# A change to a kernel

A Trainium2 kernel in raw Bass for eight cores. Each change is traced through the code before it is run; then its result is given, and at the end why.

## The inputs

From the reference program:

~~~python
kernel_name = 'mk_seq_preln_d1_jaxref_1024_51de8e'
def setup_inputs(seed: int = 0):
    np.random.seed(seed)
    _w = jnp.asarray
    def _L0_attn_setup():
        import jax, jax.numpy as jnp
        import numpy as np
        B, T, D = (1, 2048, 1024)
        H = 16
        HD = D // H
        WINDOW = 128
        NEG = -10000000000.0
        def _mask(t):
            i = jnp.arange(t)[:, None]
            j = jnp.arange(t)[None, :]
            return ((j <= i) & (j >= i - WINDOW)).astype(jnp.float32)
        def _genetic_fitness(g):
            t = g.shape[2]
            dot = jnp.einsum('bhid,bhjd->bhij', g, g)
            nrm = jnp.linalg.norm(g, axis=-1)
            corr = dot / (nrm[..., :, None] * nrm[..., None, :] + 1e-08)
            corr = jnp.nan_to_num(corr, nan=0.0, posinf=1.0, neginf=-1.0)
            m = _mask(t)[None, None]
            corr = corr * m
            corr = (corr + 1.0) / 2.0
            gene_means = jnp.mean(corr, axis=3)
            denom = gene_means + 0.5
            sum_inv = jnp.sum(1.0 / denom, axis=2, keepdims=True)
            gene_fitness = 1.0 / (denom * sum_inv)
            weighted = corr * gene_fitness[..., None]
            masked = weighted * m + (1.0 - m) * NEG
            return jax.nn.softmax(masked, axis=-1)
        key = jax.random.key(seed)
        ks = jax.random.split(key, 7)
        s = 1.0 / np.sqrt(D)
        return {'x': jax.random.normal(ks[0], (B, T, D), jnp.float32), 'Wg': jax.random.normal(ks[1], (D, D), jnp.float32) * s, 'bg': jax.random.normal(ks[2], (D,), jnp.float32) * 0.01, 'Wv': jax.random.normal(ks[3], (D, D), jnp.float32) * s, 'bv': jax.random.normal(ks[4], (D,), jnp.float32) * 0.01, 'Wo': jax.random.normal(ks[5], (D, D), jnp.float32) * s, 'bo': jax.random.normal(ks[6], (D,), jnp.float32) * 0.01}
    _L0_attn_in = _L0_attn_setup()
    def _L0_ffn_setup():
        import jax, jax.numpy as jnp
        import numpy as np
        import math
        BETA = 0.9
        THRESHOLD = 1.0
        NUM_STEPS = 5
        ALPHA = 2.0
        @jax.custom_vjp
        def spike_fn(u):
            return (u > 0).astype(u.dtype)
        def _spike_fwd(u):
            return (spike_fn(u), u)
        def _spike_bwd(u, g):
            s = jnp.pi / 2.0 * ALPHA * u
            return (g * (ALPHA / 2.0) / (1.0 + s * s),)
        spike_fn.defvjp(_spike_fwd, _spike_bwd)
        key = jax.random.key(seed)
        k1, k2, k3 = jax.random.split(key, 3)
        n_embd = 1024
        x = jax.random.normal(k1, (4, 2048, n_embd), dtype=jnp.float32)
        W_fc = jax.random.normal(k2, (4 * n_embd, n_embd), dtype=jnp.float32) / math.sqrt(n_embd)
        W_proj = jax.random.normal(k3, (n_embd, 4 * n_embd), dtype=jnp.float32) / math.sqrt(4 * n_embd)
        return {'x': x, 'W_fc': W_fc, 'W_proj': W_proj}
    _L0_ffn_in = _L0_ffn_setup()
    _d = {
        "L0_attn_x": _L0_attn_in["x"],
        "L0_attn_Wg": _L0_attn_in["Wg"],
        "L0_attn_bg": _L0_attn_in["bg"],
        "L0_attn_Wv": _L0_attn_in["Wv"],
        "L0_attn_bv": _L0_attn_in["bv"],
        "L0_attn_Wo": _L0_attn_in["Wo"],
        "L0_attn_bo": _L0_attn_in["bo"],
        "L0_ffn_W_fc": _L0_ffn_in["W_fc"],
        "L0_ffn_W_proj": _L0_ffn_in["W_proj"],
    }
    _x0 = _d["L0_attn_x"]
    _d["L0_attn_x"] = jax.random.normal(jax.random.fold_in(jax.random.key(seed), 1), (8, 2048, 1024), dtype=_x0.dtype)
    del _x0
    return _d
~~~

## The kernel

This version passes the check below. Parts that the changes do not touch are left out, as marked.

~~~python
import contextlib
import numpy as np
import ml_dtypes
import concourse.bass as bass
import concourse.mybir as mybir
F32 = mybir.dt.float32
BF16 = mybir.dt.bfloat16
AF = mybir.ActivationFunctionType
ALU = mybir.AluOpType
AX = mybir.AxisListType.X
T, D, H, HD, FF = 2048, 1024, 16, 64, 4096
NT = T // 128
NC = D // 128
NF = FF // 128
BLK = 12288
NX = 7
ND = 32
BETA, THRESHOLD, NUM_STEPS = 0.9, 1.0, 5
CONST_VALS = [0.0, 1.0, 1e-8, 1e-5]
def spike_count(y):
    one, beta = np.float32(THRESHOLD), np.float32(BETA)
    mem, n = np.float32(0.0), 0
    for _ in range(NUM_STEPS):
        reset = np.float32(1.0) if mem - one > 0 else np.float32(0.0)
        mem = np.float32(np.float32(np.float32(beta * mem) + y) - reset * one)
        n += 1 if mem - one > 0 else 0
    return n
def spike_thresholds():
    found = []
    for k in range(1, NUM_STEPS + 1):
        lo, hi = 0, int(np.float32(4.0).view(np.int32))
        while hi - lo > 1:
            mid = (lo + hi) // 2
            if spike_count(np.int32(mid).view(np.float32)) >= k:
                hi = mid
            else:
                lo = mid
        found.append(float(np.int32(lo).view(np.float32)))
    return found
def build_core():
    nc = bass.Bass("TRN2", target_bir_lowering=False)
    xin = nc.dram_tensor("xin", [T, D], F32, kind="ExternalInput")
    wgT = nc.dram_tensor("wgT", [D, D], F32, kind="ExternalInput")
    wvT = nc.dram_tensor("wvT", [D, D], F32, kind="ExternalInput")
    woT = nc.dram_tensor("woT", [D, D], F32, kind="ExternalInput")
    wfcT = nc.dram_tensor("wfcT", [D, FF], F32, kind="ExternalInput")
    wprojT = nc.dram_tensor("wprojT", [FF, D], F32, kind="ExternalInput")
    bgo = nc.dram_tensor("bgo", [2, D], F32, kind="ExternalInput")
    bvp = nc.dram_tensor("bvp", [128, NC], F32, kind="ExternalInput")
    identb = nc.dram_tensor("identb", [128, 128], BF16, kind="ExternalInput")
    onesf = nc.dram_tensor("onesf", [128, 128], F32, kind="ExternalInput")
    onesb = nc.dram_tensor("onesb", [128, 64], BF16, kind="ExternalInput")
    w64 = nc.dram_tensor("w64", [128, 128], BF16, kind="ExternalInput")
    band = nc.dram_tensor("band", [128, 1024], BF16, kind="ExternalInput")
    constsI = nc.dram_tensor("constsI", [128, 4], F32, kind="ExternalInput")
    out = nc.dram_tensor("out", [T, D], F32, kind="ExternalOutput")
    x2d = nc.dram_tensor("x2d", [T, D], F32)
    xtd = nc.dram_tensor("xtd", [NT, 128, D], BF16)
    es = contextlib.ExitStack()
    def sem(name):
        return es.enter_context(nc.semaphore("sem_" + name))
    KB = 1024
    base = (nc.sbuf_base + 63) // 64 * 64
    def at(name, off, n, dt):
        return nc.alloc_sbuf_tensor_at(name, [128, n], dt, offset=base + off)
# ... lines 66 to 72 left out
    ssq = at("ssq", o + 256, 32, F32)
    rq = at("rq", o + 384, 32, F32)
# ... lines 75 to 83 left out
    band_sb = at("band_sb", o + 2784, 1024, BF16)
    w64_sb = at("w64_sb", 4864, 128, BF16)
    bandm = at("bandm", 5120, 256, BF16)
# ... lines 87 to 89 left out
    bgB = at("bgB", o + 2 * KB, 1024, F32)
# ... lines 91 to 99 left out
    wv_sb = at("wv_sb", o + 16 * KB, 8192, BF16)
    wfcA = at("wfcA", o, 4 * 4096, BF16)
    o += 32 * KB
    R1 = at("R1", o, 4 * BLK, BF16)
    wfcB = at("wfcB", o, 4 * 4096, BF16)
    bo_sb = at("bo_sb", o + 2 * (3 * BLK + 8192 + 2048), 1024, F32)
    wpA = at("wpA", o + 32 * KB, 8 * 1024, BF16)
    wpB = at("wpB", o + 48 * KB, 12 * 1024, BF16)
    hA = at("hA", o + 72 * KB, 24 * 512, BF16)
    o += 96 * KB
    w = o
    xa = [at(f"xa{i}", w + 4 * KB * i, 1024, F32) for i in range(2)]
    w += 8 * KB
    xn = [at(f"xn{i}", w + 2 * KB * i, 1024, BF16) for i in range(2)]
    w += 4 * KB
    xnT = [at(f"xnT{i if i < 2 else i + 2}", w + 2 * KB * i, 1024, BF16) for i in range(5)]
    xnT = xnT[:2] + xnTc + xnT[2:]
    w += 10 * KB
    g_sb = [at(f"g{i}", w + 4 * KB * i, 1024, F32) for i in range(2)]
    w += 8 * KB
    gsq = at("gsq", w, 1024, F32)
    w += 4 * KB
    ghat = [at(f"ghat{i}", w + 2 * KB * i, 1024, BF16) for i in range(3)]
    w += 6 * KB
    prod = at("prod", w, 1024, F32)
# ... lines 125 to 148 left out
    psT = [esb.enter_context(nc.psum_tensor(f"psT{i}", [128, 1024], BF16)) for i in range(2)]
    esb.close()
    ps = es.enter_context(nc.psum_tensor("ps", [128, 4096], F32))
    def bank(k, n=1):
        return ps[:, 512 * k:512 * (k + n)]
    SB = [6, 2]
    FB = [6, 7, 2, 3]
    YB = [4, 0]
    s_con, s_cst, s_bg, s_bo = sem("con"), sem("cst"), sem("bg"), sem("bo")
    s_bd = sem("bd")
    s_bm, s_bb = sem("bm"), sem("bb")
    s_wg = [sem("wg0"), sem("wg1")]
    s_wv = [sem("wv0"), sem("wv1")]
    s_wo, s_wfc = sem("wo"), sem("wfc")
    s_wp = [sem(f"wp{i}") for i in range(4)]
    s_x = [sem("x0"), sem("x1")]
    s_bn, s_mv, s_lv, s_rs, s_xn = sem("bn"), sem("mv"), sem("lv"), sem("rs"), sem("xn")
    s_trx, s_xT = sem("trx"), sem("xT")
    s_G, s_g, s_sq, s_ssq = sem("G"), sem("g"), sem("sq"), sem("ssq")
    s_nm, s_id, s_bs, s_li = sem("nm"), sem("id"), sem("bs"), sem("li")
    s_lq, s_rq, s_gh = sem("lq"), sem("rq"), sem("gh")
    s_W, s_pw, s_ge, s_inv = sem("W"), sem("pw"), sem("ge"), sem("inv")
    s_g2 = sem("g2")
    s_tg = [sem(f"tg{i}") for i in range(3)]
    s_tg2 = [sem(f"tg2{i}") for i in range(2)]
    s_V, s_vev, s_bvr = sem("V"), sem("vev"), sem("bvr")
    s_Vh, s_vh = sem("Vh"), sem("vh")
    s_is, s_sm, s_scl, s_cm, s_cv = sem("is"), sem("sm"), sem("scl"), sem("cm"), sem("cv")
# ... lines 177 to 192 left out
    CST = [(onesb_sb, onesb), (bvp_sb, bvp), (w64_sb, w64)]
    N_CST = 16 * (1 + len(CST))
    TH = spike_thresholds()
    def gT(t, c, r0, n=1):
        a = BLK * (t // 4) + 512 * c + 128 * (t % 4)
        return R1[r0:r0 + 64, a:a + 128 * n]
    def g2T(t, c, r0, n=1):
        a = BLK * (t // 4) + 4096 + 512 * c + 128 * (t % 4)
        return R1[r0:r0 + 64, a:a + 128 * n]
    def turned(t, second):
        a = BLK * (t // 4) + (4096 if second else 0)
        return R1[:, a:a + 4096].rearrange("p (c q) -> p c q", c=NC)[
            :, :, 128 * (t % 4):128 * (t % 4) + 128]
    def vtile(t):
        a = BLK * (t // 4) + 8192 + 1024 * (t % 4)
        return R1[:, a:a + 1024]
    def by_head(tensor, off, row):
        return bass.AP(tensor, off, [[row, 128], [1, H], [0, HD]])
    def heads(ap):
        return ap.rearrange("p (h d) -> p h d", h=H)
    def wfc(k, f):
        src, kk = (wfcA, k) if k < 4 else (wfcB, k - 4)
        return src[:, 4096 * kk + 128 * f:4096 * kk + 128 * f + 128]
    def wproj(f, nh):
        for src, f0, f1 in ((wpA, 0, 8), (wpB, 8, 20), (wpC, 20, 28), (wpD, 28, 32)):
            if f0 <= f < f1:
                return src[:, 1024 * (f - f0) + 512 * nh:1024 * (f - f0) + 512 * nh + 512]
    def hid(f):
        return hA[:, 512 * f:512 * f + 512] if f < 24 else hB[:, 512 * (f - 24):512 * (f - 23)]
    def scores(u):
        ap = bank(SB[u % 2], 2).rearrange("p (a k) -> p a k", a=2)
        return ap[:, :, 128:512] if u < 8 else ap
    def shares(tensor, u):
        ap = tensor[:].rearrange("p (a k) -> p a k", a=2)
        return ap[:, :, 128:512] if u < 8 else ap
    def gene_bank(t, nh):
        return 1 if (t, nh) == (1, 0) else 2 + nh
    def gene_count(t, nh):
        return {(0, 0): 1, (1, 0): 2, (0, 1): 3}.get((t, nh), 2 * t + nh + 1)
    def value_bank(v):
        return 4 if v < NT - 3 else 0
    def values_at(t):
        if t < 10:
            return [(v, nh) for v, nh in ((t - 4, 1), (t - 3, 0)) if v >= 0]
        return [(6, 1)] if t == 10 else [(t - 4, 0), (t - 4, 1)]
    def wait_turned(engine, t, second):
        if second:
            engine.wait_ge(s_tg2[t % 2], 16 * (t // 2 + 1))
        else:
            engine.wait_ge(s_tg[t % 3], 16 * (t // 3 + 1))
    NB = 2 * (NT - 1) + 9 + 1
    def o_chunk(d):
        return d - 5 if 0 <= d - 5 < 2 * NT else None
    def x2_chunk(d):
        return d - 6 if 0 <= d - 6 < 2 * NT else None
    def at_step(d, first):
        return (d - first) // 2 if d >= first and (d - first) % 2 == 0 and \
            (d - first) // 2 < NT else None
    def early_f(d):
        return [2 * (d - ND), 2 * (d - ND) + 1] if d >= ND else []
    N_EARLY = 2 * (NB - ND)
    def sync_program(sp):
        sp.dma_start(out=xa[0][:], in_=xin[0:128, :]).then_inc(s_x[0], 16)
        sp.dma_start(out=con_sb[:], in_=constsI[:]).then_inc(s_con, 16)
        sp.dma_start(out=ident_sb[:], in_=identb[:]).then_inc(s_id, 16)
        sp.dma_start(out=bgB[0:1, :], in_=bgo[0:1, :]).then_inc(s_bg, 16)
        sp.dma_start(out=onesf_sb[:], in_=onesf[:]).then_inc(s_bg, 16)
        sp.dma_start(out=xa[1][:], in_=xin[128:256, :]).then_inc(s_x[1], 16)
        sp.wait_ge(s_wg[1], 16)
        sp.wait_ge(s_xn, 1)
        sp.dma_start(out=xa[0][:], in_=xin[256:384, :]).then_inc(s_x[0], 16)
        sp.dma_start(out=band_sb[:, 0:256], in_=band[:, 0:256]).then_inc(s_bd, 16)
        for t in range(1, NT + 2):
            if t + 2 < NT:
                sp.wait_ge(s_xn, t + 1)
                sp.dma_start(out=xa[t % 2][:], in_=xin[128 * (t + 2):128 * (t + 3), :]
                             ).then_inc(s_x[t % 2], 16)
            if t == 6:
                sp.dma_start(out=band_sb[:, 256:1024], in_=band[:, 256:1024]).then_inc(s_cst, 16)
                for dst, src in CST:
                    sp.dma_start(out=dst[:], in_=src[:]).then_inc(s_cst, 16)
            if t == 8:
                sp.dma_start(out=bo_sb[:], in_=bass.AP(bgo, D, [[0, 128], [1, D]])
# ... lines 276 to 287 left out
        sp.dma_start_transpose(out=turned(NT - 1, True), in_=gh2[(NT - 1) % 2][:]
                               ).then_inc(s_tg2[(NT - 1) % 2], 16)
        def load_xr(tt):
            if tt >= 2:
                sp.wait_ge(s_x2, 2 * tt - 2)
            sp.dma_start(out=xr[tt % 2][:], in_=xin[128 * tt:128 * (tt + 1), :]
                         ).then_inc(s_xr[tt % 2], 16)
        def load_xT2(b):
            for i in range(2):
                sp.wait_ge(s_xst[i], 16 * 2 * b)
            if b >= 2:
                sp.wait_ge(s_F, NF * (b - 1))
            sp.dma_start(out=xT2[b % 2][:].rearrange("p (t k) -> p t k", t=4),
                         in_=xtd[4 * b:4 * b + 4, :, :].rearrange("t p k -> p t k")
                         ).then_inc(s_xT2[b], 16)
        def load_x2r(tt):
            if tt >= 2:
                sp.wait_ge(s_o, 2 * tt - 2)
            sp.wait_ge(s_x2st[tt % 2], 16 * (tt // 2 + 1))
            sp.dma_start(out=x2r[tt % 2][:], in_=x2d[128 * tt:128 * (tt + 1), :]
                         ).then_inc(s_x2r[tt % 2], 16)
        def store_xt(tt):
            sp.wait_ge(s_xt2, tt + 1)
            sp.dma_start(out=xtd[tt, :, :], in_=xt2[tt % 2][:]).then_inc(s_xst[tt % 2], 16)
# ... lines 312 to 346 left out
    def gpsimd_program(gp):
        def load_cols(dst, src, nh, s):
            gp.dma_start(out=dst[:].rearrange("p (c d) -> p c d", c=NC)[:, :, 512 * nh:512 * nh + 512],
                         in_=src[:].rearrange("(c p) d -> p c d", p=128)[:, :, 512 * nh:512 * nh + 512]
                         ).then_inc(s, 16)
        for nh in range(2):
            load_cols(wg_sb, wgT, nh, s_wg[nh])
        gp.wait_ge(s_wg[1], 16)
        gp.wait_ge(s_bd, 16)
        gp.wait_ge(s_x[0], 32)
        gp.wait_ge(s_x[1], 32)
        load_cols(wv_sb, wvT, 0, s_wv[0])
        gp.wait_ge(s_x[0], 48)
        load_cols(wv_sb, wvT, 1, s_wv[1])
        def load_wfc(k):
            dst = wfcA[:, 4096 * k:4096 * (k + 1)] if k < 4 else wfcB[:, 4096 * (k - 4):4096 * (k - 3)]
            gp.dma_start(out=dst, in_=wfcT[128 * k:128 * (k + 1), :]).then_inc(s_wfc, 16)
        for t in range(NT):
            if t == NT - 1:
                gp.wait_ge(s_G, 2 * NT)
                load_wfc(0)
                load_wfc(1)
            if 4 <= t < 12:
                c = t - 4
                gp.dma_start(out=wo_sb[:, 1024 * c:1024 * c + 1024],
                             in_=woT[128 * c:128 * c + 128, :]).then_inc(s_wo, 16)
            gp.wait_ge(s_inv, t + 1)
            gp.wait_ge(s_gh, min(t + 2, NT))
            if t >= 2:
                wait_turned(gp, t - 2, True)
            gp.tensor_tensor(heads(gh2[t % 2][:]), heads(ghat[t % 3][:]),
                             by_head(inv_sb, H * t, 256), ALU.mult).then_inc(s_g2, 1)
# ... lines 379 to 391 left out
        def load_wproj(dst, f0, f1, s):
            gp.dma_start(out=dst[:].rearrange("p (j d) -> p j d", d=1024),
                         in_=wprojT[128 * f0:128 * f1, :].rearrange("(j p) d -> p j d", p=128)
                         ).then_inc(s, 16)
# ... lines 396 to 401 left out
    def tensor_program(te):
        def turn(dst, src):
            for c in range(NC):
                mm = te.transpose(dst[:, 128 * c:128 * c + 128], src[:, 128 * c:128 * c + 128],
                                  ident_sb[:])
            return mm
        def turn_x(t):
            te.wait_ge(s_xn, t + 1)
            if t > 0:
                te.wait_ge(s_xT, t)
            turn(psT[0], xn[t % 2]).then_inc(s_trx, 1)
        def values(v, halves=(0, 1)):
            for nh in halves:
                if v == 0 and nh == 0:
                    te.wait_ge(s_bb, 1)
                elif 0 < v < NT - 3:
                    te.wait_ge(s_vev, 2 * v - 1 + nh)
                elif v == NT - 3 and nh == 0:
                    te.wait_ge(s_cv, 2)
                elif v == NT - 2:
                    te.wait_ge(s_vev, 2 * NT - 5 + nh)
                elif v == NT - 1:
                    te.wait_ge(s_vh, nh + 1)
                if v == 0:
                    te.wait_ge(s_wv[nh], 16)
                for k in range(NC):
                    mm = te.matmul(bank(value_bank(v) + nh), xnT[v % NX][:, 128 * k:128 * k + 128],
                                   wv_sb[:, 1024 * k + 512 * nh:1024 * k + 512 * nh + 512],
                                   start=(k == 0), stop=(k == NC - 1))
                mm.then_inc(s_Vh if v >= NT - 2 else s_V, 1)
        def genes(t, nh):
            if nh == 0:
                te.wait_ge(s_xT, t + 1)
            if t == 0:
                te.wait_ge(s_wg[nh], 16)
            elif t > 1 or nh == 1:
                te.wait_ge(s_g, 2 * t - 1 + nh if t > 1 else 2)
            for k in range(NC):
                mm = te.matmul(bank(gene_bank(t, nh)), xnT[t % NX][:, 128 * k:128 * k + 128],
                               wg_sb[:, 1024 * k + 512 * nh:1024 * k + 512 * nh + 512],
                               start=(k == 0), stop=(k == NC - 1))
            mm.then_inc(s_G, 1)
        def window(q):
            te.wait_ge(s_gh, q + 1)
            if q == 0:
                te.wait_ge(s_bs, 1)
            for nh in range(2):
                if q > 0:
                    te.wait_ge(s_pw, 2 * q - 1 + nh)
                    te.matmul(bank(6 + nh), bandm[:, 0:128],
                              ghat[(q - 1) % 3][:, 512 * nh:512 * nh + 512],
                              start=True, stop=False)
                te.matmul(bank(6 + nh), bandm[:, 128:256],
                          ghat[q % 3][:, 512 * nh:512 * nh + 512],
                          start=(q == 0), stop=True).then_inc(s_W, 1)
# ... lines 457 to 459 left out
        for nh in range(2):
# ... lines 461 to 463 left out
        def constant_row(nh):
            if nh == 0:
                te.wait_ge(s_xT, NT)
                te.wait_ge(s_bvr, 1)
                te.wait_ge(s_wo, 16 * NC)
            for c in range(NC):
                mm = te.matmul(bank(nh), bvrep[:, 128 * c:128 * c + 128],
                               wo_sb[:, 1024 * c + 512 * nh:1024 * c + 512 * nh + 512],
                               start=(c == 0), stop=(c == NC - 1))
            mm.then_inc(s_cm, 1)
        genes(0, 0)
        turn_x(1)
        genes(1, 0)
        genes(0, 1)
        genes(1, 1)
        window(0)
        turn_x(2)
        for t in range(2, NT):
            genes(t, 0)
            genes(t, 1)
            if t + 1 < NT:
                turn_x(t + 1)
            window(t - 1)
            for v, nh in values_at(t):
                values(v, (nh,))
        constant_row(0)
        constant_row(1)
        window(NT - 1)
        values(NT - 4)
        te.wait_ge(s_inv, NT)
        te.matmul(ps[:, 512 * 6:512 * 6 + 256], onesf_sb[:], inv_sb[:],
                  start=True, stop=True).then_inc(s_is, 1)
        values(NT - 3, (0,))
        def score(u):
            g, p = u // 8, u % 8
            qa, b0 = 2 * g, SB[u % 2]
            if g % 2 == 0:
                te.wait_ge(s_scl, 8 * (g // 2) + p + 1)
            if p == 0:
                for t in range(qa, qa + 2):
                    wait_turned(te, t, False)
                    wait_turned(te, t, True)
            if u == 0:
                te.wait_ge(s_sm, 1)
            if u == 1:
                te.wait_ge(s_g, 2 * NT)
            if u >= 2:
                te.wait_ge(s_e, u - 1)
            if qa > 0:
                for a in range(2):
                    te.matmul(bank(b0 + a)[:, 0:128], gT(qa - 1, p, 64 * a), g2T(qa, p, 64 * a),
                              start=True, stop=True)
            for a in range(2):
                te.matmul(bank(b0 + a)[:, 128:384], gT(qa, p, 64 * a), g2T(qa, p, 64 * a, 2),
                          start=True, stop=True)
            for a in range(2):
                mm = te.matmul(bank(b0 + a)[:, 384:512], gT(qa + 1, p, 64 * a),
                               g2T(qa + 1, p, 64 * a), start=True, stop=True)
            mm.then_inc(s_S, 1)
# ... lines 523 to 528 left out
                def lhs(t, a):
                    if what == "ones":
                        return onesb_sb[:]
                    return vtile(t)[:, 128 * p + 64 * a:128 * p + 64 * a + 64]
# ... lines 533 to 567 left out
        def second_matrix(b):
            for tti in range(4):
                tt = 4 * b + tti
                y0 = YB[tt % 2]
                if tt == 0:
                    te.wait_ge(s_pv, ND)
                    te.wait_ge(s_ln, ND)
                if tt == 1:
                    te.wait_ge(s_x2, 2 * NT)
                    te.wait_ge(s_xt2, NT)
                if tt >= 2:
                    te.wait_ge(s_y, 2 * tt - 2)
                order = [(f, nh) for f in range(NF) for nh in range(2)]
                if tt == NT - 1:
                    order = [(f, nh) for nh in range(2) for f in range(NF)]
                for f, nh in order:
                    if tti == 0 and nh == 0:
                        te.wait_ge(s_h, NF * b + f + 1)
                    if tt == 0 and nh == 0 and f in (0, 8, 20, 28):
                        te.wait_ge(s_wp[(0, 8, 20, 28).index(f)], 16)
                    mm = te.matmul(bank(y0 + nh), hid(f)[:, 128 * tti:128 * tti + 128],
                                   wproj(f, nh), start=(f == 0), stop=(f == NF - 1))
                    if f == NF - 1:
                        mm.then_inc(s_pj, 1)
        score(0)
        score(1)
        values(NT - 3, (1,))
        for d in range(NB):
            oc = o_chunk(d)
            if oc is not None:
# ... lines 598 to 622 left out
            if d < ND:
                if 2 * d + 3 < 2 * ND:
                    score(2 * d + 3)
                if d < 4:
                    values(NT - 2 + d // 2, (d % 2,))
                te.wait_ge(s_m, 2 * d + 2)
                if d > 0:
                    te.wait_ge(s_ln, d)
                else:
                    te.wait_ge(s_vev, 2 * NT - 6)
                if d == 1:
                    te.wait_ge(s_vev, 2 * NT - 4)
# ... lines 635 to 644 left out
            second_matrix(b)
    def vector_program(ve):
        def stats(t):
            src = xa[t % 2]
            ve.wait_ge(s_x[t % 2], 16 * (t // 2 + 1))
            if t >= 2:
                ve.wait_ge(s_mv, t - 1)
            for i in range(2):
                ve.bn_stats(st6[t % 2][:, 6 * i:6 * i + 6], src[:, 512 * i:512 * i + 512]
                            ).then_inc(s_bn, 1)
            ve.wait_ge(s_bn, 2 * t + 2)
            ve.bn_aggr(mv[:, 2 * (t % 4):2 * (t % 4) + 2], st6[t % 2][:]).then_inc(s_mv, 1)
        def shift(t):
            m = mv[:, 2 * (t % 4):2 * (t % 4) + 1]
            ve.wait_ge(s_rs, t + 1)
            ve.scalar_tensor_tensor(m, m, -1.0, rstd[:, t % 4:t % 4 + 1], ALU.mult, ALU.mult
                                    ).then_inc(s_nm, 1)
        stats(0)
        shift(0)
        stats(1)
        shift(1)
        def summed(q):
            ve.wait_ge(s_pw, 2 * q + 2)
            if q >= 2:
                ve.wait_ge(s_inv, q - 1)
            ve.tensor_reduce(gene[:, 16 * (q % 2):16 * (q % 2) + 16], heads(prod[:]), AX, ALU.add
                             ).then_inc(s_ge, 1)
        ve.wait_ge(s_bb, 1)
        for t in range(NT + 1):
            if t > 0 and t + 2 < NT:
                stats(t + 2)
            if t == 1:
                shift(2)
            if t < NT:
                for nh in range(2):
                    ve.wait_ge(s_G, gene_count(t, nh))
                    if t >= 2:
                        ve.wait_ge(s_sq, t - 1)
                    ve.tensor_tensor(g_sb[t % 2][:, 512 * nh:512 * nh + 512],
                                     bank(gene_bank(t, nh)),
                                     bgB[:, 512 * nh:512 * nh + 512], ALU.add).then_inc(s_g, 1)
            if t > 0 and t + 2 < NT:
                shift(t + 2)
            if t >= 1:
                q = t - 1
                for nh in range(2):
                    ve.wait_ge(s_W, 2 * q + nh + 1)
                    if q == NT - 1:
                        ve.wait_ge(s_ge, q)
                    ve.tensor_tensor(prod[:, 512 * nh:512 * nh + 512], bank(6 + nh),
                                     ghat[q % 3][:, 512 * nh:512 * nh + 512], ALU.mult
                                     ).then_inc(s_pw, 1)
            if t < NT:
                ve.wait_ge(s_sq, t + 1)
                ve.tensor_reduce(ssq[:, 16 * (t % 2):16 * (t % 2) + 16], heads(gsq[:]), AX, ALU.add
                                 ).then_inc(s_ssq, 1)
            if t >= 1 and t != NT - 1:
                summed(t - 1)
            if t < NT:
                ve.wait_ge(s_rq, t + 1)
                if t >= 3:
                    ve.wait_ge(s_W, 2 * (t - 1))
                    ve.wait_ge(s_g2, t - 2)
                    wait_turned(ve, t - 3, False)
                ve.tensor_tensor(heads(ghat[t % 3][:]), heads(g_sb[t % 2][:]),
                                 by_head(rq, 16 * (t % 2), 32), ALU.mult).then_inc(s_gh, 1)
            if t == NT - 1:
                summed(t - 1)
            if t == 0:
                ve.wait_ge(s_bd, 16)
                ve.tensor_scalar(bandm[:], band_sb[:, 0:256], 1.0 / (2 * T), None, ALU.mult
                                 ).then_inc(s_bs, 1)
                stats(2)
            if t == NT - 5:
                ve.wait_ge(s_cst, N_CST)
                ve.tensor_copy(bvrep[:].rearrange("p (c q) -> p c q", c=NC),
# ... lines 721 to 723 left out
        for nh in range(2):
            ve.wait_ge(s_cm, nh + 1)
            if nh == 0:
                ve.wait_ge(s_V, 2 * NT - 10)
            ve.tensor_tensor(cvec[:, 512 * nh:512 * nh + 512], bank(nh),
                             bo_sb[:, 512 * nh:512 * nh + 512], ALU.add).then_inc(s_cv, 1)
        ve.wait_ge(s_is, 1)
        ve.tensor_reduce(isum[:], ps[:, 512 * 6:512 * 6 + 256].rearrange("p (t h) -> p h t", h=H),
                         AX, ALU.add).then_inc(s_sm, 1)
        ve.wait_ge(s_sm, 1)
        ve.reciprocal(irec[:], isum[:]).then_inc(s_sm, 1)
# ... lines 735 to 740 left out
        def scaled(u):
            g, p = u // 8, u % 8
            if g % 2 == 0 and u < 2 * ND:
                if p == 0:
                    for t in range(2 * g, 2 * g + 4):
                        wait_turned(ve, t, False)
                a = BLK * (g // 2) + 512 * p
                ve.tensor_scalar(R1[:, a:a + 512], R1[:, a:a + 512], scale2[:, p:p + 1], None,
                                 ALU.mult).then_inc(s_scl, 1)
        for u in range(4):
            scaled(u)
        def masked(u):
            ve.wait_ge(s_e, u + 1)
            e = shares(e_sb[u % 4], u)
            ve.tensor_tensor(e, e, shares(band_sb, u), ALU.mult).then_inc(s_m, 1)
        def squared(F):
            b, f = F // NF, F % NF
            ve.wait_ge(s_r, F + 1)
            if f == 0 and b > 0:
                ve.wait_ge(s_pj, 8 * b)
            ve.tensor_tensor(hid(f), frb[F % 3][:], frb[F % 3][:], ALU.mult).then_inc(s_h, 1)
# ... lines 762 to 853 left out
    def scalar_program(sc):
        sc.wait_ge(s_con, 16)
        def rstd_of(t, s_in, s_mid, s_done):
            sc.wait_ge(s_in, t + 1)
            sc.activation(lnv[:, t % 4:t % 4 + 1], mv[:, 2 * (t % 4) + 1:2 * (t % 4) + 2], AF.Ln,
                          bias=1e-5).then_inc(s_mid, 1)
            sc.wait_ge(s_mid, t + 1)
            sc.activation(rstd[:, t % 4:t % 4 + 1], lnv[:, t % 4:t % 4 + 1], AF.Exp, scale=-0.5
                          ).then_inc(s_done, 1)
        def out_x(t):
            sc.wait_ge(s_trx, t + 1)
            if t >= NX:
                sc.wait_ge(s_V, 2 * (t - NX + 1))
            sc.activation(xnT[t % NX][:], psT[0][:], AF.Identity).then_inc(s_xT, 1)
        def out_v(v, nh):
            sc.wait_ge(s_V, 2 * v + nh + 1)
            sc.activation(vtile(v)[:, 512 * nh:512 * nh + 512], bank(value_bank(v) + nh),
                          AF.Identity).then_inc(s_vev, 1)
        def normed(t):
            sc.wait_ge(s_nm, t + 1)
            if t >= 2:
                sc.wait_ge(s_trx, t - 1)
            sc.activation(xn[t % 2][:], xa[t % 2][:], AF.Identity,
                          bias=mv[:, 2 * (t % 4):2 * (t % 4) + 1], scale=rstd[:, t % 4:t % 4 + 1]
                          ).then_inc(s_xn, 1)
        rstd_of(0, s_mv, s_lv, s_rs)
        normed(0)
# ... lines 881 to 885 left out
        def unit(t):
            sc.wait_ge(s_ssq, t + 1)
            sc.activation(lnq[:], ssq[:, 16 * (t % 2):16 * (t % 2) + 16], AF.Ln, bias=1e-8
                          ).then_inc(s_lq, 1)
            sc.wait_ge(s_lq, t + 1)
            sc.activation(rq[:, 16 * (t % 2):16 * (t % 2) + 16], lnq[:], AF.Exp, scale=-0.5
                          ).then_inc(s_rq, 1)
        def inverse(q):
            ln = lni[:, 16 * (q % 2):16 * (q % 2) + 16]
            sc.wait_ge(s_ge, q + 1)
            sc.activation(ln, gene[:, 16 * (q % 2):16 * (q % 2) + 16], AF.Ln, bias=1.0
                          ).then_inc(s_li, 1)
            sc.wait_ge(s_li, q + 1)
            sc.activation(inv_sb[:, H * q:H * (q + 1)], ln, AF.Exp, scale=-1.0
                          ).then_inc(s_inv, 1)
        for t in range(NT):
            if t > 0 and t + 2 < NT:
                rstd_of(t + 2, s_mv, s_lv, s_rs)
            if t + 1 < NT and t != 1:
                out_x(t + 1)
            sc.wait_ge(s_g, 2 * t + 2)
            if t > 0:
                sc.wait_ge(s_ssq, t)
            sc.activation(gsq[:], g_sb[t % 2][:], AF.Square).then_inc(s_sq, 1)
            if t == 1:
                out_x(2)
            if t > 0 and t + 2 < NT:
                normed(t + 2)
            unit(t)
            if t == 0:
                rstd_of(2, s_mv, s_lv, s_rs)
                normed(2)
            else:
                inverse(t - 1)
            for v, nh in values_at(t):
                out_v(v, nh)
        inverse(NT - 1)
        out_v(NT - 4, 0)
        out_v(NT - 4, 1)
        def exps(u):
            sc.wait_ge(s_S, u + 1)
            if u == 0:
                sc.wait_ge(s_xn, NT)
            if u >= 4:
                sc.wait_ge(s_PV, u // 2 - 1)
            sc.activation(shares(e_sb[u % 4], u), scores(u), AF.Exp).then_inc(s_e, 1)
        def relu(F):
            sc.wait_ge(s_F, F + 1)
            if F >= 3:
                sc.wait_ge(s_h, F - 2)
            sc.activation(frb[F % 3][:], bank(FB[F % 4]), AF.Relu).then_inc(s_r, 1)
        for d in range(NB):
            if d < ND:
                exps(2 * d)
                exps(2 * d + 1)
            if d == 0:
                out_v(NT - 3, 0)
                out_v(NT - 3, 1)
            if 0 < d <= ND:
                q = d - 1
                sc.wait_ge(s_den, q + 1)
# ... lines 947 to 981 left out
def prep_inputs(xb, Wg, bg, Wv, bv, Wo, bo, W_fc, W_proj):
# ... lines 983 to 986 left out
    band = np.concatenate([i <= j, i >= j], axis=1).astype(f32)
    return {
# ... lines 989 to 1000 left out
        "band": np.tile(band, (1, 4)).astype(bf),
        "constsI": np.tile(np.array([CONST_VALS], dtype=f32), (128, 1)),
# ... lines 1003 to 1021 left out
~~~

## The check

Each version is built for the chip and then run in the instruction-level simulator with its race detector on. The run must end, and the outputs must be finite and agree with the reference within bounds. A version can fail by a data race, a semaphore race, a deadlock, NaN or inf, wrong values, a read of memory that it has not written, or a refusal by the build. The simulator fills memory that was never written with NaN and refuses most reads of bytes that still belong to an earlier tile.

## Change 1, to the kernel above

~~~diff
--- before.py
+++ after.py
@@ -103,6 +103,7 @@
     R1 = at("R1", o, 4 * BLK, BF16)
     wfcB = at("wfcB", o, 4 * 4096, BF16)
     bo_sb = at("bo_sb", o + 2 * (3 * BLK + 8192 + 2048), 1024, F32)
+    xe = [at(f"xe{i}", o + 2 * 3 * BLK + 4 * KB * i, 1024, F32) for i in range(4)]
     wpA = at("wpA", o + 32 * KB, 8 * 1024, BF16)
     wpB = at("wpB", o + 48 * KB, 12 * 1024, BF16)
     hA = at("hA", o + 72 * KB, 24 * 512, BF16)
@@ -162,6 +163,7 @@
     s_wo, s_wfc = sem("wo"), sem("wfc")
     s_wp = [sem(f"wp{i}") for i in range(4)]
     s_x = [sem("x0"), sem("x1")]
+    s_xe = [sem(f"xe{i}") for i in range(4)]
     s_bn, s_mv, s_lv, s_rs, s_xn = sem("bn"), sem("mv"), sem("lv"), sem("rs"), sem("xn")
     s_trx, s_xT = sem("trx"), sem("xT")
     s_G, s_g, s_sq, s_ssq = sem("G"), sem("g"), sem("sq"), sem("ssq")
@@ -225,16 +227,27 @@
     def shares(tensor, u):
         ap = tensor[:].rearrange("p (a k) -> p a k", a=2)
         return ap[:, :, 128:512] if u < 8 else ap
+    def x_tile(t):
+        return xe[t - 2] if 2 <= t < 6 else xa[t % 2]
+    def wait_x(engine, t):
+        if 2 <= t < 6:
+            engine.wait_ge(s_xe[t - 2], 16)
+        else:
+            engine.wait_ge(s_x[t % 2], 16 * (t // 2 + 1 if t < 2 else t // 2 - 1))
     def gene_bank(t, nh):
-        return 1 if (t, nh) == (1, 0) else 2 + nh
+        return (1, 4)[nh] if t == 1 else 2 + nh
     def gene_count(t, nh):
         return {(0, 0): 1, (1, 0): 2, (0, 1): 3}.get((t, nh), 2 * t + nh + 1)
-    def value_bank(v):
-        return 4 if v < NT - 3 else 0
+    V_ORDER = [(v, 0) for v in range(4)] + [(v, 1) for v in range(4)] + \
+        [(v, nh) for v in range(4, NT - 3) for nh in range(2)]
+    V_BEHIND = [0, 0, 0, 2, 3, 2, 1, 2, 2, 1, 2, 2, 1, 2, 2, 2]
+    V_UNTIL = [sum(V_BEHIND[:t + 1]) for t in range(NT)]
     def values_at(t):
-        if t < 10:
-            return [(v, nh) for v, nh in ((t - 4, 1), (t - 3, 0)) if v >= 0]
-        return [(6, 1)] if t == 10 else [(t - 4, 0), (t - 4, 1)]
+        return range(V_UNTIL[t] - V_BEHIND[t], V_UNTIL[t])
+    def v_done(v):
+        return V_ORDER.index((v, 1)) + 1
+    def value_bank(i):
+        return 4 + i % 2
     def wait_turned(engine, t, second):
         if second:
             engine.wait_ge(s_tg2[t % 2], 16 * (t // 2 + 1))
@@ -258,15 +271,21 @@
         sp.dma_start(out=bgB[0:1, :], in_=bgo[0:1, :]).then_inc(s_bg, 16)
         sp.dma_start(out=onesf_sb[:], in_=onesf[:]).then_inc(s_bg, 16)
         sp.dma_start(out=xa[1][:], in_=xin[128:256, :]).then_inc(s_x[1], 16)
+        sp.wait_ge(s_wg[0], 16)
+        sp.dma_start(out=xe[0][:], in_=xin[256:384, :]).then_inc(s_xe[0], 16)
+        sp.dma_start(out=band_sb[:, 0:256], in_=band[:, 0:256]).then_inc(s_bd, 16)
         sp.wait_ge(s_wg[1], 16)
-        sp.wait_ge(s_xn, 1)
-        sp.dma_start(out=xa[0][:], in_=xin[256:384, :]).then_inc(s_x[0], 16)
-        sp.dma_start(out=band_sb[:, 0:256], in_=band[:, 0:256]).then_inc(s_bd, 16)
-        for t in range(1, NT + 2):
-            if t + 2 < NT:
-                sp.wait_ge(s_xn, t + 1)
-                sp.dma_start(out=xa[t % 2][:], in_=xin[128 * (t + 2):128 * (t + 3), :]
-                             ).then_inc(s_x[t % 2], 16)
+        sp.dma_start(out=xe[1][:], in_=xin[384:512, :]).then_inc(s_xe[1], 16)
+        def load_x(t):
+            sp.wait_ge(s_xn, t - 1)
+            sp.dma_start(out=x_tile(t)[:], in_=xin[128 * t:128 * (t + 1), :]
+                         ).then_inc(s_xe[t - 2] if t < 6 else s_x[t % 2], 16)
+        load_x(4)
+        for t in range(2, NT + 2):
+            if t < 5:
+                load_x(t + 3)
+            elif 5 < t < NT - 2:
+                load_x(t + 2)
             if t == 6:
                 sp.dma_start(out=band_sb[:, 256:1024], in_=band[:, 256:1024]).then_inc(s_cst, 16)
                 for dst, src in CST:
@@ -352,11 +371,10 @@
         for nh in range(2):
             load_cols(wg_sb, wgT, nh, s_wg[nh])
         gp.wait_ge(s_wg[1], 16)
+        load_cols(wv_sb, wvT, 0, s_wv[0])
         gp.wait_ge(s_bd, 16)
-        gp.wait_ge(s_x[0], 32)
-        gp.wait_ge(s_x[1], 32)
-        load_cols(wv_sb, wvT, 0, s_wv[0])
-        gp.wait_ge(s_x[0], 48)
+        wait_x(gp, 3)
+        wait_x(gp, 4)
         load_cols(wv_sb, wvT, 1, s_wv[1])
         def load_wfc(k):
             dst = wfcA[:, 4096 * k:4096 * (k + 1)] if k < 4 else wfcB[:, 4096 * (k - 4):4096 * (k - 3)]
@@ -366,8 +384,8 @@
                 gp.wait_ge(s_G, 2 * NT)
                 load_wfc(0)
                 load_wfc(1)
-            if 4 <= t < 12:
-                c = t - 4
+            if 5 <= t < 13:
+                c = t - 5
                 gp.dma_start(out=wo_sb[:, 1024 * c:1024 * c + 1024],
                              in_=woT[128 * c:128 * c + 128, :]).then_inc(s_wo, 16)
             gp.wait_ge(s_inv, t + 1)
@@ -410,32 +428,40 @@
             if t > 0:
                 te.wait_ge(s_xT, t)
             turn(psT[0], xn[t % 2]).then_inc(s_trx, 1)
-        def values(v, halves=(0, 1)):
-            for nh in halves:
-                if v == 0 and nh == 0:
-                    te.wait_ge(s_bb, 1)
-                elif 0 < v < NT - 3:
-                    te.wait_ge(s_vev, 2 * v - 1 + nh)
-                elif v == NT - 3 and nh == 0:
-                    te.wait_ge(s_cv, 2)
-                elif v == NT - 2:
-                    te.wait_ge(s_vev, 2 * NT - 5 + nh)
-                elif v == NT - 1:
-                    te.wait_ge(s_vh, nh + 1)
-                if v == 0:
-                    te.wait_ge(s_wv[nh], 16)
-                for k in range(NC):
-                    mm = te.matmul(bank(value_bank(v) + nh), xnT[v % NX][:, 128 * k:128 * k + 128],
-                                   wv_sb[:, 1024 * k + 512 * nh:1024 * k + 512 * nh + 512],
-                                   start=(k == 0), stop=(k == NC - 1))
-                mm.then_inc(s_Vh if v >= NT - 2 else s_V, 1)
+        def value_half(v, nh, at_bank):
+            for k in range(NC):
+                mm = te.matmul(bank(at_bank), xnT[v % NX][:, 128 * k:128 * k + 128],
+                               wv_sb[:, 1024 * k + 512 * nh:1024 * k + 512 * nh + 512],
+                               start=(k == 0), stop=(k == NC - 1))
+            return mm
+        def values(i):
+            v, nh = V_ORDER[i]
+            if v == 0:
+                te.wait_ge(s_wv[nh], 16)
+            if i == 0:
+                te.wait_ge(s_g, 4)
+            if i >= 2:
+                te.wait_ge(s_vev, i - 1)
+            value_half(v, nh, value_bank(i)).then_inc(s_V, 1)
+        def last_values(v, nh):
+            if v == NT - 3 and nh == 0:
+                te.wait_ge(s_cv, 2)
+            elif v == NT - 2:
+                te.wait_ge(s_vev, 2 * NT - 5 + nh)
+            elif v == NT - 1:
+                te.wait_ge(s_vh, nh + 1)
+            value_half(v, nh, nh).then_inc(s_Vh if v >= NT - 2 else s_V, 1)
         def genes(t, nh):
             if nh == 0:
                 te.wait_ge(s_xT, t + 1)
             if t == 0:
                 te.wait_ge(s_wg[nh], 16)
-            elif t > 1 or nh == 1:
-                te.wait_ge(s_g, 2 * t - 1 + nh if t > 1 else 2)
+            elif (t, nh) == (1, 1):
+                te.wait_ge(s_bb, 1)
+            elif t == 2:
+                te.wait_ge(s_g, (1, 3)[nh])
+            elif t > 2:
+                te.wait_ge(s_g, 2 * t - 1 + nh)
             for k in range(NC):
                 mm = te.matmul(bank(gene_bank(t, nh)), xnT[t % NX][:, 128 * k:128 * k + 128],
                                wg_sb[:, 1024 * k + 512 * nh:1024 * k + 512 * nh + 512],
@@ -475,25 +501,49 @@
         turn_x(1)
         genes(1, 0)
         genes(0, 1)
+        turn_x(2)
         genes(1, 1)
+        genes(2, 0)
+        genes(2, 1)
+        turn_x(3)
         window(0)
-        turn_x(2)
-        for t in range(2, NT):
+        genes(3, 0)
+        genes(3, 1)
+        values(0)
+        window(1)
+        turn_x(4)
+        values(1)
+        genes(4, 0)
+        genes(4, 1)
+        window(2)
+        values(2)
+        values(3)
+        turn_x(5)
+        values(4)
+        genes(5, 0)
+        genes(5, 1)
+        window(3)
+        turn_x(6)
+        for i in values_at(5):
+            values(i)
+        window(4)
+        for t in range(6, NT):
             genes(t, 0)
             genes(t, 1)
             if t + 1 < NT:
                 turn_x(t + 1)
             window(t - 1)
-            for v, nh in values_at(t):
-                values(v, (nh,))
+            for i in values_at(t):
+                values(i)
         constant_row(0)
         constant_row(1)
         window(NT - 1)
-        values(NT - 4)
+        values(2 * (NT - 4))
+        values(2 * (NT - 4) + 1)
         te.wait_ge(s_inv, NT)
         te.matmul(ps[:, 512 * 6:512 * 6 + 256], onesf_sb[:], inv_sb[:],
                   start=True, stop=True).then_inc(s_is, 1)
-        values(NT - 3, (0,))
+        last_values(NT - 3, 0)
         def score(u):
             g, p = u // 8, u % 8
             qa, b0 = 2 * g, SB[u % 2]
@@ -591,7 +641,7 @@
                         mm.then_inc(s_pj, 1)
         score(0)
         score(1)
-        values(NT - 3, (1,))
+        last_values(NT - 3, 1)
         for d in range(NB):
             oc = o_chunk(d)
             if oc is not None:
@@ -624,7 +674,7 @@
                 if 2 * d + 3 < 2 * ND:
                     score(2 * d + 3)
                 if d < 4:
-                    values(NT - 2 + d // 2, (d % 2,))
+                    last_values(NT - 2 + d // 2, d % 2)
                 te.wait_ge(s_m, 2 * d + 2)
                 if d > 0:
                     te.wait_ge(s_ln, d)
@@ -645,8 +695,8 @@
             second_matrix(b)
     def vector_program(ve):
         def stats(t):
-            src = xa[t % 2]
-            ve.wait_ge(s_x[t % 2], 16 * (t // 2 + 1))
+            src = x_tile(t)
+            wait_x(ve, t)
             if t >= 2:
                 ve.wait_ge(s_mv, t - 1)
             for i in range(2):
@@ -663,6 +713,32 @@
         shift(0)
         stats(1)
         shift(1)
+        def added(t, nh):
+            ve.wait_ge(s_G, gene_count(t, nh))
+            if t >= 2:
+                ve.wait_ge(s_sq, t - 1)
+                ve.wait_ge(s_gh, t - 1)
+            ve.tensor_tensor(g_sb[t % 2][:, 512 * nh:512 * nh + 512], bank(gene_bank(t, nh)),
+                             bgB[:, 512 * nh:512 * nh + 512], ALU.add).then_inc(s_g, 1)
+        def lengths(t):
+            ve.wait_ge(s_sq, t + 1)
+            ve.tensor_reduce(ssq[:, 16 * (t % 2):16 * (t % 2) + 16], heads(gsq[:]), AX, ALU.add
+                             ).then_inc(s_ssq, 1)
+        def unit_genes(t):
+            ve.wait_ge(s_rq, t + 1)
+            if t >= 3:
+                ve.wait_ge(s_W, 2 * (t - 1))
+                ve.wait_ge(s_g2, t - 2)
+                wait_turned(ve, t - 3, False)
+            ve.tensor_tensor(heads(ghat[t % 3][:]), heads(g_sb[t % 2][:]),
+                             by_head(rq, 16 * (t % 2), 32), ALU.mult).then_inc(s_gh, 1)
+        def products(q):
+            for nh in range(2):
+                ve.wait_ge(s_W, 2 * q + nh + 1)
+                ve.wait_ge(s_ge, q)
+                ve.tensor_tensor(prod[:, 512 * nh:512 * nh + 512], bank(6 + nh),
+                                 ghat[q % 3][:, 512 * nh:512 * nh + 512], ALU.mult
+                                 ).then_inc(s_pw, 1)
         def summed(q):
             ve.wait_ge(s_pw, 2 * q + 2)
             if q >= 2:
@@ -670,51 +746,58 @@
             ve.tensor_reduce(gene[:, 16 * (q % 2):16 * (q % 2) + 16], heads(prod[:]), AX, ALU.add
                              ).then_inc(s_ge, 1)
         ve.wait_ge(s_bb, 1)
-        for t in range(NT + 1):
-            if t > 0 and t + 2 < NT:
+        added(0, 0)
+        stats(2)
+        added(1, 0)
+        shift(2)
+        added(0, 1)
+        stats(3)
+        added(1, 1)
+        shift(3)
+        lengths(0)
+        ve.wait_ge(s_bd, 16)
+        ve.tensor_scalar(bandm[:], band_sb[:, 0:256], 1.0 / (2 * T), None, ALU.mult
+                         ).then_inc(s_bs, 1)
+        unit_genes(0)
+        added(2, 0)
+        added(2, 1)
+        lengths(1)
+        stats(4)
+        products(0)
+        shift(4)
+        unit_genes(1)
+        added(3, 0)
+        added(3, 1)
+        lengths(2)
+        summed(0)
+        products(1)
+        unit_genes(2)
+        stats(5)
+        summed(1)
+        shift(5)
+        products(2)
+        lengths(3)
+        added(4, 0)
+        added(4, 1)
+        summed(2)
+        unit_genes(3)
+        for t in range(4, NT + 1):
+            if t + 2 < NT:
                 stats(t + 2)
-            if t == 1:
-                shift(2)
+            if 4 < t < NT:
+                added(t, 0)
+                added(t, 1)
+            if t + 2 < NT:
+                shift(t + 2)
+            products(t - 1)
             if t < NT:
-                for nh in range(2):
-                    ve.wait_ge(s_G, gene_count(t, nh))
-                    if t >= 2:
-                        ve.wait_ge(s_sq, t - 1)
-                    ve.tensor_tensor(g_sb[t % 2][:, 512 * nh:512 * nh + 512],
-                                     bank(gene_bank(t, nh)),
-                                     bgB[:, 512 * nh:512 * nh + 512], ALU.add).then_inc(s_g, 1)
-            if t > 0 and t + 2 < NT:
-                shift(t + 2)
-            if t >= 1:
-                q = t - 1
-                for nh in range(2):
-                    ve.wait_ge(s_W, 2 * q + nh + 1)
-                    if q == NT - 1:
-                        ve.wait_ge(s_ge, q)
-                    ve.tensor_tensor(prod[:, 512 * nh:512 * nh + 512], bank(6 + nh),
-                                     ghat[q % 3][:, 512 * nh:512 * nh + 512], ALU.mult
-                                     ).then_inc(s_pw, 1)
-            if t < NT:
-                ve.wait_ge(s_sq, t + 1)
-                ve.tensor_reduce(ssq[:, 16 * (t % 2):16 * (t % 2) + 16], heads(gsq[:]), AX, ALU.add
-                                 ).then_inc(s_ssq, 1)
-            if t >= 1 and t != NT - 1:
+                lengths(t)
+            if t != NT - 1:
                 summed(t - 1)
             if t < NT:
-                ve.wait_ge(s_rq, t + 1)
-                if t >= 3:
-                    ve.wait_ge(s_W, 2 * (t - 1))
-                    ve.wait_ge(s_g2, t - 2)
-                    wait_turned(ve, t - 3, False)
-                ve.tensor_tensor(heads(ghat[t % 3][:]), heads(g_sb[t % 2][:]),
-                                 by_head(rq, 16 * (t % 2), 32), ALU.mult).then_inc(s_gh, 1)
+                unit_genes(t)
             if t == NT - 1:
                 summed(t - 1)
-            if t == 0:
-                ve.wait_ge(s_bd, 16)
-                ve.tensor_scalar(bandm[:], band_sb[:, 0:256], 1.0 / (2 * T), None, ALU.mult
-                                 ).then_inc(s_bs, 1)
-                stats(2)
             if t == NT - 5:
                 ve.wait_ge(s_cst, N_CST)
                 ve.tensor_copy(bvrep[:].rearrange("p (c q) -> p c q", c=NC),
@@ -724,7 +807,7 @@
         for nh in range(2):
             ve.wait_ge(s_cm, nh + 1)
             if nh == 0:
-                ve.wait_ge(s_V, 2 * NT - 10)
+                ve.wait_ge(s_V, v_done(NT - 5))
             ve.tensor_tensor(cvec[:, 512 * nh:512 * nh + 512], bank(nh),
                              bo_sb[:, 512 * nh:512 * nh + 512], ALU.add).then_inc(s_cv, 1)
         ve.wait_ge(s_is, 1)
@@ -863,17 +946,18 @@
         def out_x(t):
             sc.wait_ge(s_trx, t + 1)
             if t >= NX:
-                sc.wait_ge(s_V, 2 * (t - NX + 1))
+                sc.wait_ge(s_V, v_done(t - NX))
             sc.activation(xnT[t % NX][:], psT[0][:], AF.Identity).then_inc(s_xT, 1)
-        def out_v(v, nh):
-            sc.wait_ge(s_V, 2 * v + nh + 1)
-            sc.activation(vtile(v)[:, 512 * nh:512 * nh + 512], bank(value_bank(v) + nh),
+        def out_v(i):
+            v, nh = V_ORDER[i]
+            sc.wait_ge(s_V, i + 1)
+            sc.activation(vtile(v)[:, 512 * nh:512 * nh + 512], bank(value_bank(i)),
                           AF.Identity).then_inc(s_vev, 1)
         def normed(t):
             sc.wait_ge(s_nm, t + 1)
             if t >= 2:
                 sc.wait_ge(s_trx, t - 1)
-            sc.activation(xn[t % 2][:], xa[t % 2][:], AF.Identity,
+            sc.activation(xn[t % 2][:], x_tile(t)[:], AF.Identity,
                           bias=mv[:, 2 * (t % 4):2 * (t % 4) + 1], scale=rstd[:, t % 4:t % 4 + 1]
                           ).then_inc(s_xn, 1)
         rstd_of(0, s_mv, s_lv, s_rs)
@@ -898,30 +982,65 @@
             sc.wait_ge(s_li, q + 1)
             sc.activation(inv_sb[:, H * q:H * (q + 1)], ln, AF.Exp, scale=-1.0
                           ).then_inc(s_inv, 1)
-        for t in range(NT):
-            if t > 0 and t + 2 < NT:
-                rstd_of(t + 2, s_mv, s_lv, s_rs)
-            if t + 1 < NT and t != 1:
-                out_x(t + 1)
-            sc.wait_ge(s_g, 2 * t + 2)
+        def squares(t):
+            sc.wait_ge(s_g, 4 if t == 1 else 2 * t + 2 if t else 3)
             if t > 0:
                 sc.wait_ge(s_ssq, t)
             sc.activation(gsq[:], g_sb[t % 2][:], AF.Square).then_inc(s_sq, 1)
-            if t == 1:
-                out_x(2)
-            if t > 0 and t + 2 < NT:
+        out_x(1)
+        rstd_of(2, s_mv, s_lv, s_rs)
+        normed(2)
+        out_x(2)
+        squares(0)
+        rstd_of(3, s_mv, s_lv, s_rs)
+        normed(3)
+        unit(0)
+        squares(1)
+        out_x(3)
+        unit(1)
+        squares(2)
+        rstd_of(4, s_mv, s_lv, s_rs)
+        normed(4)
+        out_v(0)
+        out_x(4)
+        unit(2)
+        squares(3)
+        out_v(1)
+        inverse(0)
+        rstd_of(5, s_mv, s_lv, s_rs)
+        inverse(1)
+        normed(5)
+        out_v(2)
+        out_v(3)
+        out_x(5)
+        unit(3)
+        squares(4)
+        inverse(2)
+        rstd_of(6, s_mv, s_lv, s_rs)
+        out_v(4)
+        out_x(6)
+        normed(6)
+        unit(4)
+        inverse(3)
+        for t in range(5, NT):
+            if t + 2 < NT:
+                rstd_of(t + 2, s_mv, s_lv, s_rs)
+            if t > 5 and t + 1 < NT:
+                out_x(t + 1)
+            squares(t)
+            if t + 2 < NT:
                 normed(t + 2)
             unit(t)
-            if t == 0:
-                rstd_of(2, s_mv, s_lv, s_rs)
-                normed(2)
-            else:
-                inverse(t - 1)
-            for v, nh in values_at(t):
-                out_v(v, nh)
+            inverse(t - 1)
+            for i in values_at(t):
+                out_v(i)
         inverse(NT - 1)
-        out_v(NT - 4, 0)
-        out_v(NT - 4, 1)
+        out_v(2 * (NT - 4))
+        out_v(2 * (NT - 4) + 1)
+        def last_v(nh):
+            sc.wait_ge(s_V, 2 * (NT - 3) + nh + 1)
+            sc.activation(vtile(NT - 3)[:, 512 * nh:512 * nh + 512], bank(nh), AF.Identity
+                          ).then_inc(s_vev, 1)
         def exps(u):
             sc.wait_ge(s_S, u + 1)
             if u == 0:
@@ -939,8 +1058,8 @@
                 exps(2 * d)
                 exps(2 * d + 1)
             if d == 0:
-                out_v(NT - 3, 0)
-                out_v(NT - 3, 1)
+                last_v(0)
+                last_v(1)
             if 0 < d <= ND:
                 q = d - 1
                 sc.wait_ge(s_den, q + 1)
~~~

### Trace

1. The hunks in order.
   - `xe`: four fp32 tiles of 4 KiB at byte 73728 of R1, over block 3.
   - `s_xe`: four new semaphores.
   - `x_tile`, `wait_x`: tiles 2 to 5 use xe. `gene_bank(1,1)` becomes bank 4. `V_ORDER`, `V_BEHIND`, `V_UNTIL`, `v_done` and `value_bank(i)` re-order values and alternate banks 4 and 5.
   - Sync: `load_x`, with the loop starting at t=2.
   - Gpsimd: `wv0` is loaded earlier, and `wo_sb` loads move one trip later.
   - Tensor: `values(i)`, `last_values`, new waits in `genes`, hand-written first trips.
   - Vector: `added`, `lengths`, `unit_genes`, `products`, hand-written first trips.
   - Scalar: `out_v(i)`, `squares`, `last_v`, hand-written first trips.

2. Space and aliasing of xe. Four tiles take 16384 bytes, 73728 to 90112 of R1. In elements that is 36864 to 45056, which are the gT and g2T columns of tiles 12 to 15. `bo_sb` starts at byte 94208, clear of it. Tile 5 is last read by `normed(5)`, while `turned(12, ...)` needs the much later ghat 12, which depends through `s_xn`, `s_xT`, `s_G` and `s_g` on later tiles. No overlap in time results.

3. x counts. `s_x[0]` gets 16 for tile 0 and 32 for tile 6; `wait_x` asks `16 * (6 // 2 - 1)` = 32. Tile 7 on `s_x[1]` likewise asks 32. Tile 15 asks 16*6 = 96, from tiles 1, 7, 9, 11, 13, 15, six loads. `load_x(8)` overwrites xa[0] after `s_xn` >= 7, which is `normed(6)`. Each count agrees.

4. Does `stats(4)` overwrite mv slot 0 too soon? It waits on xe[2], loaded after `sp.wait_ge(s_xn, t - 1)` = 3, so `normed(0)` has finished. `stats(5)` similarly follows `s_xn` >= 4. Closed by that line.

5. PSUM banks at the start. genes(1,1) writes bank 4 behind `te.wait_ge(s_bb, 1)`. `values(0)` reuses bank 4 after `s_g` >= 4, and the fourth increment is `added(1, 1)` in the order (0,0), (1,0), (0,1), (1,1). genes(2,0) in bank 2 waits `s_g` 1, and genes(2,1) in bank 3 waits 3, the matching readers. From i=2, `s_vev` >= i-1 means value i-2 has left its bank. The reuse is ordered.

6. First trips for progress. Tensor: turn_x(2) needs `s_xn` 3. Scalar issues `normed(2)` before `out_x(2)`, and vector gives `shift(2)` after `added(1, 0)`, whose `s_G` 2 is earlier on the tensor queue. turn_x(3) needs `s_xn` 4; scalar issues `normed(3)` before `out_x(3)`. `squares(0)` asks `s_g` 3 and vector has `added(0, 1)` in time. These proceed.

7. Tiles 4 and 5. Scalar: `rstd_of(4)`, `normed(4)`, `out_v(0)`, `out_x(4)`. Tensor: `values(0)`, `window(1)`, `turn_x(4)`. `window(1)` needs `s_gh` 2 from `unit_genes(1)`, whose `s_rq` 2 comes from `unit(1)`, earlier on scalar. For tile 5, `normed(5)` is ahead of `out_x(5)`; its `shift(5)` follows `summed(1)`, which has `s_pw` 4. turn_x(5) can therefore run with `s_xn` 6. Both trips close.

8. Tile 6. The scalar lines are, in order: `rstd_of(6, s_mv, s_lv, s_rs)`, `out_v(4)`, `out_x(6)`, `normed(6)`, `unit(4)`. Can `out_x(6)` be satisfied ahead of `normed(6)`?
   - `out_x(6)` does `sc.wait_ge(s_trx, t + 1)`, so `s_trx` >= 7.
   - `s_trx` gains one per `turn_x`. turn_x(0) to turn_x(5) give 6, so the seventh is turn_x(6).
   - turn_x(6) does `te.wait_ge(s_xn, t + 1)`, so `s_xn` >= 7.
   - `s_xn` gains one per `normed`, in order 0 to 15. `normed(0)` to `normed(5)` give 6. The seventh is `normed(6)`.
   - `normed(6)` is behind `out_x(6)` on the scalar queue.

   The Trainium skill, on the PSUM page, states that the ScalarE queue is strict FIFO, so `normed(6)` cannot pass the blocked instruction. The cycle is `out_x(6)` to turn_x(6) to `normed(6)` to `out_x(6)`.

9. Could another increment break the cycle? The left-out scalar lines 881 to 885 precede the tile loop and sit where tiles 0 and 1 are set up. Could they contain an extra `normed` or raise `s_xn`? The unchanged program's waits settle the count: `normed(t)` runs for t=0, the hidden tile 1, then 2 and t+2, and `exps` waits `s_xn` NT = 16, with the sync line `sp.wait_ge(s_xn, t + 1)` using tile t's completion as exactly t+1. An extra increment would also let turn_x read an unwritten xn. The same holds for `s_trx`, which `out_x(t)` reads as t+1. In the previous version `normed(t + 2)` came one trip before `out_x(t + 2)`; in the rest of the new code too, for example `normed(7)` in trip t=5 comes before `out_x(7)` in trip 6. Only tile 6 is reversed.

10. Is the block reached on every schedule? Up to it: `out_v(4)` needs `s_V` 5 from tensor's `values(4)`, which waits for `s_wv[1]` and `s_vev` 3; `rstd_of(6)` needs `s_mv` 7 from `stats(6)`, loaded by `load_x(6)` after `normed(4)`. Neither depends on timing. Any earlier stall would still be a hang.

11. What stays behind. Vector waits in `unit_genes(4)` for `s_rq` 5 from `unit(4)`, which is behind the stuck `out_x(6)`. Tensor holds at turn_x(6), so genes(6,0) never starts. Sync passes `load_x(7)`, which asks `s_xn` 6, and then at t=6 stops in `load_x(8)`, which asks 7. All queues end up waiting.

12. Remaining places. `v_done(0)` = 5 for xnT slot 0, since (0,1) is at index 4, and `v_done(11)` = 24 matches 24 values. `V_UNTIL[15]` = 24, leaving values 24 and 25 to the explicit calls. `last_v(0)` waits `s_V` 27, the first `last_values` increment. No fault there.

13. Weighing. Addresses, banks and semaphore counts hold on the printed lines. The reversal of `out_x(6)` and `normed(6)` is a certain cycle between the scalar and tensor queues, met before any output is written. The forecast is a deadlock.

Verdict before the run: it deadlocks (chance of passing: 2 in 100).

### Result

The version deadlocked.

~~~text
DeadlockException: Deadlock detected!
simulate(): machine quiescent with 5 timeline(s) still parked — deadlock:
  Core 0: ACT waits for PE, PE waits for ACT.
  Core 0: ACT is stuck at I-7556 (EventSemaphore, just before kernel.py:950): sem_trx (Sem128) is 6 and must be >= 7. PE I-819 (Matmult, kernel.py:423) would add 1, but comes 9 instructions after I-810, where PE is stuck; 9 more instructions would add to it.
  Core 0: PE is stuck at I-810 (EventSemaphore, just before kernel.py:423): sem_xn (Sem127) is 6 and must be >= 7. ACT I-7560 (Activation, kernel.py:960) would add 1, but comes 4 instructions after I-7556, where ACT is stuck; 9 more instructions would add to it.
  Core 0: SP is stuck at I-168 (EventSemaphore, just before kernel.py:281): sem_xn (Sem127) is 6 and must be >= 7. ACT I-7560 (Activation, kernel.py:960) would add 1, but comes 4 instructions after I-7556, where ACT is stuck; 9 more instructions would add to it.
  Core 0: DVE is stuck at I-5777 (EventSemaphore, just after kernel.py:746): sem_rq (Sem139) is 4 and must be >= 5. ACT I-7564 (Activation, kernel.py:975) would add 1, but comes 8 instructions after I-7556, where ACT is stuck; 11 more instructions would add to it.
  Core 0: PL is stuck at I-479 (EventSemaphore, just before kernel.py:395): sem_inv (Sem144) is 3 and must be >= 4. ACT I-7568 (Activation, kernel.py:983) would add 1, but comes 12 instructions after I-7556, where ACT is stuck; 12 more instructions would add to it.
~~~

## Trying a fix

Step 8 found this cycle: ACT is parked in `out_x(6)` with `s_trx` at 6 of 7, PE in `turn_x(6)` with `s_xn` at 6 of 7, and the missing increment, `normed(6)`, lies 4 instructions behind ACT's wait. The repair puts `normed(6)` ahead of `out_x(6)`, as every other tile has it.

~~~diff
--- before.py
+++ after.py
@@ -1019,6 +1019,6 @@
         rstd_of(6, s_mv, s_lv, s_rs)
         out_v(4)
+        normed(6)
         out_x(6)
-        normed(6)
         unit(4)
         inverse(3)
~~~

`normed(6)` needs `s_nm` 7 and `s_trx` 5. Vector, parked in `unit_genes(4)`, is already past `shift(6)`, and six turns are done, so `s_xn` reaches 7 and `turn_x(6)` frees `out_x(6)`. The load of tile 8 still waits for `normed(6)`, so xa[0] is safe, and no count changes. The later trips close on the printed waits. The remaining risk is a race that the deadlock hid, or the moved `wo_sb` loads, whose address is left out. Chance of passing: 88 in 100.

The patched version passed the check.

The pass confirms that the swap cures the cycle and that the check finds no second fault behind it. It does not prove each hunk alone, and the patched version was not run on a chip. No semaphore, wait or count is added; `out_x(6)` could not finish before `normed(6)` in any order, so the swap forbids no order that could have run. No other printed tile has this reversal; for tiles 0 and 1 part of the order stands in the left-out lines 881 to 885, and the parked counts of 6 show that both tiles got through. The later trips also contain left-out lines, such as those of the sync program, and for these only the pass speaks. The forecast's risk about `wo_sb` did not show.

## Why change 1 failed

An instruction cannot wait for work that needs a later instruction of its own in-order queue. The rule comes from the code's waits and from the Trainium skill's PSUM page, which makes the ScalarE queue strict FIFO. Before the change, the loop issued `normed(t + 2)` a trip ahead of `out_x(t + 2)`, and that protected these lines. A chip would hang as well, by the same waits and FIFO order (not run).

The trace in hindsight. The forecast of a deadlock was right. Step 8 decided it, and step 11's account of the queues left behind matches the message.

Step 9 reasoned about the left-out lines 881 to 885 from the surrounding counts; the two stalled counts in the message settle that those lines add nothing extra. Step 10's claim that the queues reach this point is settled by ACT being parked exactly there.

Recounted for steps 3 and 12: tile 15 waits for 96 from six loads, and `V_UNTIL[15]` and `v_done(11)` are both 24. The message could not test the later trips; the patched version ran through them and passed.

To carry over. When a pipelined loop's first trips are written out by hand, check for each tile that the instruction producing it stands ahead, on its own in-order queue, of any instruction that waits for another engine to consume that tile. Check the tile at the seam with the remaining loop as well.
